# A change to a kernel

A Trainium2 kernel in raw Bass. Each change is traced through the code before it is run; then its result is given, and at the end why.

## The inputs

From the reference program:

~~~python
kernel_name = 'mk_perceiver_d1_seqx_r8_d2a0ea'
~~~

The reference program's inputs, by name, type and shape:

~~~text
x: float32 [128, 32, 128]
ctx_768: float32 [128, 257, 96]
L0_xattn_Wq: float32 [128, 1024]
L0_xattn_Wk: float32 [96, 1024]
L0_xattn_Wv: float32 [96, 1024]
L0_xattn_Wo: float32 [1024, 128]
L0_xattn_bo: float32 [128]
L0_attn_mix_k: float32 [1, 1, 128]
L0_attn_mix_v: float32 [1, 1, 128]
L0_attn_mix_r: float32 [1, 1, 128]
L0_attn_W_key: float32 [128, 128]
L0_attn_W_value: float32 [128, 128]
L0_attn_W_receptance: float32 [128, 128]
L0_attn_W_output: float32 [128, 128]
L0_attn_time_decay: float32 [16]
L0_attn_time_first: float32 [16]
L0_ffn_Wr: float32 [8, 128]
L0_ffn_br: float32 [8]
L0_ffn_W1: float32 [8, 512, 128]
L0_ffn_b1: float32 [8, 512]
L0_ffn_W2: float32 [8, 128, 512]
L0_ffn_b2: float32 [8, 128]
~~~

## The kernel

This version passes the check below. Parts that the changes do not touch are left out, as marked.

~~~python
from contextlib import ExitStack
import concourse.bass as bass
from concourse import mybir
ALU = mybir.AluOpType
ACT = mybir.ActivationFunctionType
AX = mybir.AxisListType
F32 = mybir.dt.float32
F16 = mybir.dt.float16
I32 = mybir.dt.int32
U32 = mybir.dt.uint32
P = 128
EPS = 1e-5
FMAX = 3.4028234663852886e38
def wait(eng, sem, value):
    if isinstance(value, int) and value <= 0:
        return
    eng.wait_ge(sem, value)
class Chain:
    def __init__(self, eng, sem):
        self.eng, self.sem, self.base, self.count = eng, sem, 0, 0
# ... lines 21 to 29 left out
def perceiver_layer_kernel(nc, x, ctx, ctxT, WqT, WkT, WvT, Wo, bo, mixT, W4T, WrT, br, W1T, b1T_d, W2T, b2, out):
    B, N, C = x.shape
    _, M, CC = ctx.shape
    HD = WqT.shape[0]
    H = 16
    D = HD // H
    SCALE = float(D) ** -0.5
    TOK = B * N
    G = TOK // P
    GB = P // N
    QT = H * N // P
    Q = H * N
    MC = M // P
    LAST = M - 1
    assert M == MC * P + 1 and Q == 512
    NP2 = 2
    CH = 8
    CT = G // CH
    SEQ = CT * GB
    T = CT * P
    E = WrT.shape[1]
    FF = W1T.shape[2]
    FC = FF // P
    HS = C // H
    R3 = 3
    MG = 2
    MS = MG * GB
    MT = MG * P
    MCH = G // MG
    LR = R3 * QT
    RW = C + 3
    NT = G + E
    UN = 4
# ... lines 63 to 65 left out
    top = ExitStack()
    def sb(name, shape, dt=F32):
        return top.enter_context(nc.sbuf_tensor(name, shape, dt))
# ... lines 69 to 75 stand in the diff
        one = sb("one", [P, 1])
        ident = sb("ident", [P, P], F16)
# ... lines 78 to 84 left out
        stats2 = sb("stats2", [P, MG, 6])
        mv = sb("mv", [P, MG, 2])
# ... lines 87 to 93 left out
        GQ = G // NQ
# ... lines 95 to 99 left out
        xn2 = sb("xn2", [P, MG, C])
        xT33 = sb("xT33", [P, MS, N + 1])
        dx = sb("dx", [P, MT])
        mdx = sb("mdx", [P, 2, MT])
        xm = sb("xm", [P, 2, MT])
        ek = sb("ek", [P, MT])
        er = sb("er", [P, MT])
        er1 = sb("er1", [P, MT])
        esum = sb("esum", [P, MT])
        ekv = sb("ekv", [P, MT])
# ... lines 110 to 118 left out
        oT = sb("oT", [P, MT])
        w2T = sb("w2T", [P, 4, C])
        wka = sb("wka", [P, C])
        wkb = sb("wkb", [P, C])
# ... lines 123 to 130 left out
        blk = sb("blk", [P, P])
# ... lines 132 to 147 left out
        s_abl = sem("s_abl")
        s_xn1 = sem("s_xn1")
        s_x1T = sem("s_x1T")
        s_x1h = sem("s_x1h")
        s_x1l = sem("s_x1l")
# ... lines 153 to 183 stand in the diff
        s_y = sem("s_y")
        s_res = sem("s_res")
# ... lines 186 to 189 left out
        s_m = {n: sem("m_" + n) for n in ("w", "zero", "stat", "mv", "rs", "rs2", "xd", "xn", "xT", "xc", "k", "v", "r", "ek", "er", "er1", "sum",
                                          "esum", "dx", "mdx", "xm", "ekv", "fab", "cs", "st", "scl", "sst", "dn", "num", "dm",
                                          "rec", "o", "y", "res", "stat3")}
# ... lines 193 to 212 left out
        def asb(name, shape, dt=F32):
            return arena.enter_context(nc.sbuf_tensor(name, shape, dt))
        x1h = asb("x1h", [P, TOK], F16)
        x1l = asb("x1l", [P, TOK], F16)
# ... lines 217 to 219 left out
        Bhi = asb("Bhi", [CC, H, C], F16)
        Blo = asb("Blo", [CC, H, C], F16)
        raw = asb("raw", [P, NP2, GB, MC, CC])
        NC8 = NP2 * GB
        chi = asb("chi", [P, NC8, MC, CC], F16)
        clo = asb("clo", [P, NC8, MC, CC], F16)
        c256 = asb("c256", [P, CC])
        c256h = asb("c256h", [P, CC], F16)
# ... lines 228 to 245 stand in the diff
        warena = ExitStack()
        wqT = warena.enter_context(nc.sbuf_tensor("wqT", [P, H // 2, P], F32))
        wkT = warena.enter_context(nc.sbuf_tensor("wkT", [P, H // 2, CC], F32))
        wvT = warena.enter_context(nc.sbuf_tensor("wvT", [P, H // 2, CC], F32))
        wo_r = warena.enter_context(nc.sbuf_tensor("wo_r", [P, H // 2, C], F32))
# ... lines 251 to 253 left out
        def lsb(name, shape, dt=F32):
            return late.enter_context(nc.sbuf_tensor(name, shape, dt))
# ... lines 256 to 280 left out
        before = lsb("before", [P, G, E])
        slot = lsb("slot", [P, G, E])
        gt = lsb("gt", [P, E, G])
        tiles = lsb("tiles", [P, E])
# ... lines 285 to 298 left out
        hh = lsb("hh", [P, UN, FC, P], F16)
        hl = lsb("hl", [P, UN, FC, P], F16)
        yb = lsb("yb", [P, UN, C + 1])
        yout = lsb("yout", [P, UN, C])
        idx = lsb("idx", [P, UN], U32)
# ... lines 304 to 310 stand in the diff
        ctx_main = ctx[:, 0:MC * P, :].rearrange("b (p s) c -> p b s c", s=MC)
        def heads(buf, k):
# ... lines 313 to 330 stand in the diff
                    last = nc.tensor.matmul(bank[b][0:CC, hh * P:(hh + 1) * P], w[:, h, :], a[:, tok],
                                            start=(k == 0), stop=(k == 2))
# ... lines 333 to 361 stand in the diff
        def exists(n, last=B):
            return not isinstance(n, int) or 0 <= n < last
        def pe_step(it, j):
# ... lines 365 to 416 stand in the diff
            if n == 5:
                wait(nc.scalar, s_w2, 32)
                nc.scalar.activation(nlw[:, :], dcy, ACT.Exp).then_inc(s_texp, 1)
                wait(nc.scalar, s_m["zero"], 5)
            if n == 7:
                wait(nc.scalar, s_tdve, 2)
                wait(nc.scalar, s_tab, 1)
# ... lines 424 to 433 stand in the diff
                if k % GQ == 0:
                    nc.vector.wait_ge(s_x[k // GQ], 16)
                nc.vector.bn_stats(stats[:, k, :], X[:, k, :]).then_inc(s_ln, 1)
            for k in groups:
                nc.vector.wait_ge(s_ln, k + 1)
                nc.vector.bn_aggr(mv1[:, k, :], stats[:, k, :]).then_inc(s_mv1, 1)
        def dve_norm1(u):
            wait(nc.vector, s_x1T, u - 1)
            wait(nc.vector, s_rst1, u // 2 + 1)
            for t in range(CT):
                k = CT * u + t
                last = nc.vector.tensor_scalar(xn[:, u % 2, t, :], X[:, k, :], mv1[:, k, 0:1], rst1[:, k:k + 1],
                                               ALU.subtract, ALU.mult)
            last.then_inc(s_xn1, 1)
        def dve_early(n):
            n = n_static(n)
            if n in (0, 1):
                dve_moments1(range(GQ + CT * n, GQ + CT * n + CT))
            if n in (4, 6):
                dve_moments1(range(2 * GQ + CT * (n - 4) // 2, 2 * GQ + CT * (n - 4) // 2 + CT))
            if n in (8, 10):
                dve_moments1(range(3 * GQ + CT * (n - 8) // 2, 3 * GQ + CT * (n - 8) // 2 + CT))
            if n is not None and n + 1 in UNIT:
                dve_norm1(UNIT[n + 1])
            if n == 5:
                wait(nc.vector, s_w2, 32)
                nc.vector.tensor_scalar(omm[:, :], mix[:, 0:1], -1.0, 1.0, ALU.mult, ALU.add).then_inc(s_tdve, 1)
                wait(nc.vector, s_texp, 1)
                nc.vector.tensor_scalar(nlw2[:, :], nlw[:, :], -1.0, None, ALU.mult).then_inc(s_tdve, 1)
                wait(nc.vector, s_tdve, 2)
                nc.vector.tensor_scalar(wka[:, :], w2T[:, 0, :], mix[:, 0:1], None, ALU.mult).then_inc(s_m["w"], 1)
                nc.vector.tensor_scalar(wkb[:, :], w2T[:, 0, :], omm[:, :], None, ALU.mult).then_inc(s_m["w"], 1)
            if n == 7:
                wait(nc.vector, s_texp, 2)
                nc.vector.reciprocal(iap[:, :], apw[:, :]).then_inc(s_tdve, 1)
# ... lines 469 to 483 stand in the diff
        def pool_rstd1(q):
            sl = slice(GQ * q, GQ * (q + 1))
# ... lines 486 to 528 left out
        def pe_mix_free(it, j):
            prev = n_static(it)
            prev = None if prev is None else 8 * it + j - 1
            if prev is not None and -1 <= prev < 3:
                wait(nc.tensor, s_abl, 6 + prev)
            if prev in UNIT:
                wait(nc.tensor, s_x1l, UNIT[prev] + 1)
            if j == 0 and chunk(it, 2) is not None:
# ... lines 537 to 720 stand in the diff
                wait(nc.vector, s_m["res"], it - 2)
        def dve_stat(it, j, g, jj, gp):
            if jj == 1 and exists(g - 2, G):
                nc.vector.bn_stats(stats2[:, gp, :],
                                   X[:, bass.ds(g - 2, 1), :].rearrange("p o c -> p (o c)")).then_inc(s_m["stat"], 1)
# ... lines 726 to 757 left out
        def dve_mix_b(it, j):
            if j in (3, 4) and chunk(it, 2) is not None:
                dve_scans(it - 2, j - 3, 1)
            if j == -1 and chunk(it, 3) is not None:
                c = it - 3
                wait(nc.vector, s_m["o"], c)
                wait(nc.vector, s_m["sst"], 2 * c + 2)
                nc.vector.scalar_tensor_tensor(num[:, :], ekv[:, :], nlw[:, 1:2], sst[:, 0, :], ALU.mult, ALU.add)\
                    .then_inc(s_m["num"], 1)
                wait(nc.vector, s_m["rec"], c)
                wait(nc.vector, s_m["er1"], c + 1)
                wait(nc.vector, s_m["dn"], c + 1)
                nc.vector.scalar_tensor_tensor(denm[:, :], den[:, :], 1e-6, er1[:, :], ALU.max, ALU.mult)\
                    .then_inc(s_m["dm"], 1)
        def dve_mix_c(it, j):
            if j == 0 and chunk(it, 3) is not None:
                c = it - 3
                wait(nc.vector, s_m["o"], c)
                wait(nc.vector, s_m["dm"], c + 1)
                nc.vector.reciprocal(rec[:, :], denm[:, :]).then_inc(s_m["rec"], 1)
        def dve_mix_end(it, j):
            if j == 5 and chunk(it, 3) is not None:
# ... lines 780 to 786 stand in the diff
                wait(nc.vector, s_m["fab"], 2 * c)
# ... lines 788 to 794 stand in the diff
                                    one[:, 0:1].unsqueeze(2).broadcast_to([P, MC, CC]), ALU.mult)\
                .then_inc(s_chi, 1)
# ... lines 797 to 832 stand in the diff
                c = it - 1
                r = 6 * c
                wait(nc.gpsimd, s_m["mv"], MG * (c + 1))
                wait(nc.gpsimd, s_m["xn"], c)
                nc.gpsimd.tensor_tensor(vep[:, :], mv[:, :, 1], consts[:, 0, 0:MG], ALU.add).then_inc(s_m["rs"], 1)
# ... lines 838 to 915 left out
        def time(a):
            return a.rearrange("p (s n) -> p s n", n=N)
# ... lines 918 to 950 left out
        def dve_norm(i, par, s):
            for t in range(CT):
                k = CT * i + t
                last = nc.vector.tensor_scalar(xn[:, par, t, :], X[:, bass.ds(k, 1), :].rearrange("p o c -> p (o c)"),
# ... lines 955 to 957 left out
        def pe_norm_T(par, b, s):
            for t in range(CT):
                last = nc.tensor.transpose(bank[b][:, t * P:(t + 1) * P], xn[:, par, t, :], identf[:, :])
            last.then_inc(s, 1)
        @block.sync
        def _(sp):
            GX = G // NQ
            def load_x(i):
# ... lines 966 to 978 stand in the diff
            sp.dma_start(wkT[:, :, :], WkT.rearrange("(a p) c -> p a c", p=P)).then_inc(s_w, 16)
            sp.dma_start(wqT[:, :, :], WqT.rearrange("(a p) c -> p a c", p=P)).then_inc(s_w, 16)
            sp.dma_start(c256[:, :], ctx[:, LAST, :]).then_inc(s_c256, 16)
# ... lines 982 to 992 left out
            sp.dma_start(mix[:, :], mixT).then_inc(s_w2, 16)
            sp.wait_ge(s_zd, 16 * R3)
            sp.wait_ge(s_raw0, 2)
            load_z(0, 0)
            load_z(1, 1)
# ... lines 998 to 1015 stand in the diff
            sp.dma_start(b2b[:, :, 0:C], b2.rearrange("(o e) d -> o e d", o=1).broadcast_to([P, E, C])).then_inc(s_w3, 16)
            sp.wait_ge(s_ftab, 8)
            sp.dma_start(sorted_rows.rearrange("(t p) c -> p t c", p=P),
                         fill[:, :].unsqueeze(1).broadcast_to([P, NT, RW])).then_inc(s_fill, 16)
# ... lines 1020 to 1036 left out
        def _(pool):
# ... lines 1038 to 1051 left out
            nc.gpsimd.tensor_copy(c256h[:, :], c256[:, :]).then_inc(s_ch, 1)
# ... lines 1053 to 1067 stand in the diff
            nc.gpsimd.memset(onesh[:, :], 1.0).then_inc(s_ftab, 1)
# ... lines 1069 to 1110 left out
        def _(act):
            for k in range(4):
                act.wait_ge(s_ab, k + 1)
# ... lines 1114 to 1122 stand in the diff
            drain_mix(act_step)
# ... lines 1124 to 1159 left out
        def _(pe):
# ... lines 1161 to 1163 left out
            for k in range(4):
                for a in range(4):
                    lo, pair = (k % 2) * D, k // 2 * 4 + a
                    last = nc.tensor.matmul(bank[4 + k][:, a * CC:(a + 1) * CC], wqT[lo:lo + D, pair, :],
# ... lines 1168 to 1171 left out
            pe_norm_T(0, 3, s_x1T)
            pe_warm(6)
            pe.wait_ge(s_abl, 4)
            pe.wait_ge(s_x1l, 1)
# ... lines 1176 to 1182 stand in the diff
                if i < CH:
                    pe.wait_ge(s_f["xn"], i + 1)
                    wait(pe, s_f["xc"], i - 1)
                    pe_norm_T(i % 2, 4 * (i % 2), s_f["xT"])
                if i:
# ... lines 1188 to 1190 left out
                    for t in range(CT):
                        last = nc.tensor.matmul(bank[1 + 4 * (k % 2)][:, t * E:(t + 1) * E],
# ... lines 1193 to 1231 left out
        def _(dve):
            dve_moments1(range(GQ))
            for k in range(4):
                dve.wait_ge(s_abh, k + 1)
                nc.vector.scalar_tensor_tensor(heads(Alo, k), bank[4 + k][:, 0:4 * CC].rearrange("p (a c) -> p a c", a=4),
                                               SCALE, heads(Ahi, k), ALU.mult, ALU.subtract).then_inc(s_abl, 1)
# ... lines 1238 to 1245 stand in the diff
            dve.wait_ge(s_rst1, NQ)
# ... lines 1247 to 1336 left out
def kernel(**inputs):
# ... lines 1338 to 1343 left out
    B, M, CC = ctx.shape
    C = given['x'].shape[2]
    main = ctx[:, :M - 1].reshape(B, (M - 1) // 2, 2, CC).transpose(0, 3, 2, 1).reshape(B, CC, M - 1)
    w1, w2 = given['L0_ffn_W1'], given['L0_ffn_W2']
    E, FF, _ = w1.shape
    FC = FF // C
# ... lines 1350 to 1372 left out
~~~

## The check

Each version is built for the chip and then run in the instruction-level simulator with its race detector on. The run must end, and the outputs must be finite and agree with the reference within bounds. A version can fail by a data race, a semaphore race, a deadlock, NaN or inf, wrong values, a read of memory that it has not written, or a refusal by the build. The simulator fills memory that was never written with NaN and refuses most reads of bytes that still belong to an earlier tile.

## Change 1, to the kernel above

~~~diff
--- before.py
+++ after.py
@@ -69,7 +69,9 @@
     def sem(name):
         return top.enter_context(nc.semaphore(name))
     with top:
-        bank = [top.enter_context(nc.psum_tensor(f"bank{i}", [P, 512], F32)) for i in range(8)]
+        quad = top.enter_context(nc.psum_tensor("quad", [P, 4, 512], F32))
+        bank = [quad[:, i, :] for i in range(4)]
+        bank += [top.enter_context(nc.psum_tensor(f"bank{i}", [P, 512], F32)) for i in range(4, 8)]
         R = sb("R", [P, G, RW])
         X = R[:, :, 0:C]
         identf = sb("identf", [P, P])
@@ -153,31 +155,28 @@
         s_bo = sem("s_bo")
         s_raw0 = sem("s_raw0")
         s_ctx = [sem(f"s_ctx{i}") for i in range(NP2)]
+        s_ctxT = [sem(f"s_ctxT{i}") for i in range(NP2)]
         s_chi = sem("s_chi")
         s_clo = sem("s_clo")
         s_c256 = sem("s_c256")
         s_ch = sem("s_ch")
         s_zd = sem("s_zd")
-        s_ctxT = [sem(f"s_ctxT{i}") for i in range(NP2)]
-        s_cTh = sem("s_cTh")
         s_z = [sem(f"s_z{i}") for i in range(NP2)]
-        s_cT = sem("s_cT")
         s_q = sem("s_q")
-        s_qh = sem("s_qh")
-        s_ql = sem("s_ql")
+        s_qf = sem("s_qf")
         s_S = sem("s_S")
         s_nmax = sem("s_nmax")
         s_exp = sem("s_exp")
         s_rs = sem("s_rs")
-        s_pn = sem("s_pn")
+        s_p4 = sem("s_p4")
+        s_Ph = sem("s_Ph")
+        s_Pl = sem("s_Pl")
+        s_go = sem("s_go")
+        s_T = [sem(f"s_T{i}") for i in range(NP2)]
         s_ehi = sem("s_ehi")
         s_elo = sem("s_elo")
         s_left = sem("s_left")
         s_L12 = sem("s_L12")
-        s_T = [[sem(f"s_T{par}{h}") for h in range(2)] for par in range(NP2)]
-        s_go = sem("s_go")
-        s_Ph = sem("s_Ph")
-        s_Pl = sem("s_Pl")
         s_PV = sem("s_PV")
         s_Oh = sem("s_Oh")
         s_Ol = sem("s_Ol")
@@ -228,18 +227,15 @@
         c256l = asb("c256l", [P, CC], F16)
         rawT = asb("rawT", [CC, NP2, GB, M])
         Z = asb("Z", [P, NP2, GB, QT, CC], F16)
-        MP = M + 1
-        cT = asb("cT", [CC, 4, 2, MP], F16)
-        qh = asb("qh", [CC, NP2, GB, Q], F16)
-        ql = asb("ql", [CC, NP2, GB, Q], F16)
+        qf = asb("qf", [CC, NP2, GB, Q])
         nmax = asb("nmax", [P, NP2, QT])
         sums = asb("sums", [P, NP2, QT])
         rsum = asb("rsum", [P, NP2, QT])
-        Pe = asb("Pe", [P, NP2, QT, M])
-        Pn = asb("Pn", [P, NP2, QT, M])
+        p4 = asb("p4", [P, NP2, QT])
         e12p = asb("e12p", [P, NP2, P], F16)
-        PHL = asb("PHL", [P, NP2, 2, 2, 2, MC * P], F16)
-        PT = asb("PT", [P, NP2, 2, 2 * 2 * MC, P], F16)
+        MK = MC * P
+        PHL = asb("PHL", [P, NP2, QT, 2, MK], F16)
+        PT = asb("PT", [P, NP2, QT * 2 * MC, P], F16)
         L12 = asb("L12", [P, NP2, P], F16)
         Oh = asb("Oh", [CC, NP2, H, P], F16)
         Ol = asb("Ol", [CC, NP2, H, P], F16)
@@ -304,7 +300,6 @@
         late.close()
         bankh = [b[:, :].bitcast(F16) for b in bank]
         zdram = nc.dram_tensor("last_rows", [R3, B, CC], F16, kind="Internal").ap()
-        SB = (0, 1, 2, 0)
         xt_dram = x.rearrange("(g b) n c -> (b n) g c", b=GB)
         out_rows = out.rearrange("b n c -> (b n) c")
         sorted_rows = nc.dram_tensor("sorted_rows", [NT * P, RW], F32, kind="Internal").ap()
@@ -313,18 +308,15 @@
             return buf[:, :, :].rearrange("p (q two) c -> p two q c", two=2)[:, k % 2, 4 * (k // 2):4 * (k // 2) + 4, :]
         def where(it, j):
             return 8 * it + j, 2 * it + j // GB, j % GB, (j // GB) % NP2
-        def pe_scores(n, par, b, s4, tiles):
-            wait(nc.tensor, s_cTh, n + 1)
-            wait(nc.tensor, s_cT, n + 1)
-            for t in tiles:
-                wait(nc.tensor, s_exp, QT * n + 1 if t == 3 else QT * (n - 1) + (t or 3) + 1)
-                for k, (w, c) in enumerate(((qh, 0), (qh, 1), (ql, 0))):
-                    last = nc.tensor.matmul(bank[SB[t]][:, 0:M], w[:, par, b, t * P:(t + 1) * P],
-                                            cT[:, s4, c, 0:M], start=(k == 0), stop=(k == 2))
-                last.then_inc(s_S, 1)
+        def pe_scores(n, gpar, b, turns):
+            wait(nc.tensor, s_ctxT[gpar], 16 * turns)
+            for t in range(QT):
+                wait(nc.tensor, s_Pl, QT * (n - 1) + t + 1)
+                nc.tensor.matmul(bank[t][:, 0:M], qf[:, gpar, b, t * P:(t + 1) * P], rawT[:, gpar, b, :],
+                                 start=True, stop=True).then_inc(s_S, 1)
         QB = (0, 1, 2, 3)
-        def pe_q(k, c, tok, b=3, free=None):
-            wait(nc.tensor, s_ql, k if free is None else free)
+        def pe_q(k, c, tok, b=4, free=None):
+            wait(nc.tensor, s_qf, k if free is None else free)
             for hh in range(QT):
                 h = QT * c + hh
                 for k, (w, a) in enumerate(((Ahi, x1h), (Ahi, x1l), (Alo, x1h))):
@@ -333,29 +325,29 @@
             last.then_inc(s_q, 1)
         def pe_pv(n, par, s8, gp, b, pairs, turns):
             wait(nc.tensor, s_Ol, n)
+            wait(nc.tensor, s_T[par], 16 * turns)
             k = 0
-            for h in range(2):
-                wait(nc.tensor, s_T[par][h], 16 * turns)
             for w, hl in ((chi, 0), (clo, 0), (chi, 1)):
                 for c in range(MC):
-                    p = PT[:, par, :, :, :].rearrange("p h (l t c) r -> p h l t c r", l=2, t=2)
-                    nc.tensor.matmul(bank[6][0:CC, :], w[:, s8, c, :], p[:, :, hl, :, c, :], start=(k == 0), stop=False)
+                    p = PT[:, par, :, :].rearrange("p (t l c) r -> p t l c r", t=QT, l=2)[:, :, hl, c, :]
+                    nc.tensor.matmul(bank[5][0:CC, :], w[:, s8, c, :], p, start=(k == 0), stop=False)
                     k += 1
             wait(nc.tensor, s_L12, n + 1)
             if b == 0:
                 wait(nc.tensor, s_z[gp], 16 * QT * pairs)
             for t in range(QT):
-                last = nc.tensor.matmul(bank[6][0:CC, t * P:(t + 1) * P], Z[:, gp, b, t, :], L12[:, par, :],
+                last = nc.tensor.matmul(bank[5][0:CC, t * P:(t + 1) * P], Z[:, gp, b, t, :], L12[:, par, :],
                                         start=False, stop=(t == QT - 1))
             last.then_inc(s_PV, 1)
-        def pe_y(n, part, par):
-            wait(nc.tensor, s_res, n - 5)
+        def pe_y(n, part, par, groups):
+            if part == 0:
+                wait(nc.tensor, s_res, groups)
             if n_static(n) == 5:
                 wait(nc.tensor, s_abl, 8)
             for h in range(part * QT, part * QT + QT):
                 for k, (o, w) in enumerate(((Oh, Bhi), (Oh, Blo), (Ol, Bhi))):
-                    last = nc.tensor.matmul(bank[7][:, 512 - C:512], o[:, par, h, :], w[:, h, :],
-                                            start=(h == part * QT and k == 0), stop=(h == part * QT + QT - 1 and k == 2))
+                    last = nc.tensor.matmul(bank[7][:, 0:C], o[:, par, h, :], w[:, h, :],
+                                            start=(h == 0 and k == 0), stop=(h == H - 1 and k == 2))
             last.then_inc(s_y, 1)
         def n_static(n):
             return n if isinstance(n, int) else None
@@ -365,52 +357,52 @@
             n, g, jj, gp = where(it, j)
             if exists(n + 1):
                 if (j + 1) % GB == 0:
-                    wait(nc.tensor, s_ql, n + 5)
-                pe_scores(n + 1, ((j + 1) // GB) % NP2, (j + 1) % GB, (j + 1) % 4, (0, 1, 2))
-            if exists(n + 5):
+                    wait(nc.tensor, s_qf, n + 5)
+                pe_scores(n + 1, ((j + 1) // GB) % NP2, (j + 1) % GB, it + 1 + (j + 1) // NC8)
+            if exists(n):
                 pe_mix_free(it, j)
-                pe_q(n + 5, (j + 1) % GB, bass.ds(P * (g + 1 + (jj + 1) // GB), P))
-            if exists(n + 1):
-                pe_scores(n + 1, ((j + 1) // GB) % NP2, (j + 1) % GB, (j + 1) % 4, (3,))
+                wait(nc.tensor, s_elo, n + 1)
+                wait(nc.tensor, s_L12, n)
+                nc.tensor.transpose(bankh[6][:, 1024 - P:1024], e12p[:, n_par(j), :], ident[:, :]).then_inc(s_left, 1)
             if exists(n - 1):
                 pe_pv(n - 1, (j - 1) % NP2, (j - 1) % NC8, ((j - 1) // GB) % NP2, (j - 1) % GB,
                       it + 1 + (j - 1) // NC8, 4 * it + (j - 1) // 2 + 1)
+            if exists(n + 5):
+                pe_q(n + 5, (j + 1) % GB, bass.ds(P * (g + 1 + (jj + 1) // GB), P))
             if exists(n - 5):
                 if jj == 1:
                     wait(nc.tensor, s_Ol, GB * g)
-                wait(nc.tensor, s_L12, n if n_static(n) is None else min(n, B))
-                pe_y(n, (jj + 3) % GB, gp if jj == 0 else 1 - gp)
+                pe_y(n, (jj + 3) % GB, gp if jj == 0 else 1 - gp, g - 1)
             if exists(n):
-                wait(nc.tensor, s_elo, n + 1)
-                wait(nc.tensor, s_L12, n)
-                nc.tensor.transpose(bankh[7][:, 0:P], e12p[:, n_par(j), :], ident[:, :]).then_inc(s_left, 1)
+                wait(nc.tensor, s_L12, n + 1)
             pe_mix(it, j, n)
             pe_early(n)
         def chunk(it, back):
             c = it - back
             return c if exists(c, MCH) else None
-        UNIT = {4: 1, 6: 2, 8: 3, 10: 4, 12: 5, 14: 6, 20: 7}
+        UNIT = {4: 1, 6: 2, 8: 3, 10: 4, 12: 5, 13: 6, 14: 7}
         def pe_early(n):
             n = n_static(n)
             if n is not None and -1 <= n < 3:
                 k = n + 1
-                wait(nc.tensor, s_ql, n + 6)
+                wait(nc.tensor, s_abl, 4 + k)
                 wait(nc.tensor, s_wvo, 32)
                 for a in range(4):
                     lo, pair = (k % 2) * D, k // 2 * 4 + a
-                    last = nc.tensor.matmul(bank[3][0:CC, a * C:(a + 1) * C], wvT[lo:lo + D, pair, :],
+                    last = nc.tensor.matmul(bank[6][0:CC, a * C:(a + 1) * C], wvT[lo:lo + D, pair, :],
                                             wo_r[lo:lo + D, pair, :], start=True, stop=True)
                 last.then_inc(s_ab, 1)
             if n in UNIT:
-                wait(nc.tensor, s_ql, n + 6)
+                wait(nc.tensor, s_abl, 8)
+                wait(nc.tensor, s_x1l, UNIT[n])
                 wait(nc.tensor, s_xn1, UNIT[n] + 1)
-                pe_norm_T(UNIT[n] % 2, 3, s_x1T)
+                pe_norm_T(UNIT[n] % 2, 6, s_x1T)
         def act_early(n):
             n = n_static(n)
             if n is not None and -1 <= n < 3:
                 k = n + 1
                 wait(nc.scalar, s_ab, 5 + k)
-                nc.scalar.activation(heads(Bhi, k), bank[3][0:CC, :].rearrange("p (a c) -> p a c", a=4), ACT.Copy)\
+                nc.scalar.activation(heads(Bhi, k), bank[6][0:CC, :].rearrange("p (a c) -> p a c", a=4), ACT.Copy)\
                     .then_inc(s_abh, 1)
             if n in UNIT:
                 act_x1h(UNIT[n])
@@ -424,10 +416,10 @@
                 nc.scalar.activation(apw[:, :], tt[:, :], ACT.Exp, scale=nlw2[:, 0:1]).then_inc(s_texp, 1)
         def act_x1h(u):
             wait(nc.scalar, s_x1T, u + 1)
-            nc.scalar.activation(x1h[:, T * u:T * (u + 1)], bank[3][:, :], ACT.Copy).then_inc(s_x1h, 1)
+            nc.scalar.activation(x1h[:, T * u:T * (u + 1)], bank[6 if u else 3][:, :], ACT.Copy).then_inc(s_x1h, 1)
         def dve_x1l(u):
             wait(nc.vector, s_x1h, u + 1)
-            nc.vector.tensor_tensor(x1l[:, T * u:T * (u + 1)], bank[3][:, :], x1h[:, T * u:T * (u + 1)],
+            nc.vector.tensor_tensor(x1l[:, T * u:T * (u + 1)], bank[6 if u else 3][:, :], x1h[:, T * u:T * (u + 1)],
                                     ALU.subtract).then_inc(s_x1l, 1)
         def dve_moments1(groups):
             for k in groups:
@@ -469,15 +461,13 @@
             if n == 4:
                 wait(nc.vector, s_bo, 1)
             if n == 20:
-                wait(nc.vector, s_bo, 2)
-            if n == 24:
                 wait(nc.vector, s_bo, CH)
         def dve_early_end(n):
             n = n_static(n)
             if n is not None and -1 <= n < 3:
                 k = n + 1
                 wait(nc.vector, s_abh, 5 + k)
-                nc.vector.tensor_tensor(heads(Blo, k), bank[3][0:CC, :].rearrange("p (a c) -> p a c", a=4),
+                nc.vector.tensor_tensor(heads(Blo, k), bank[6][0:CC, :].rearrange("p (a c) -> p a c", a=4),
                                         heads(Bhi, k), ALU.subtract).then_inc(s_abl, 1)
             if n in UNIT:
                 dve_x1l(UNIT[n])
@@ -537,184 +527,158 @@
                 wait(nc.tensor, s_m["xc"], it - 1)
             if j == 1 and chunk(it, 2) is not None:
                 wait(nc.tensor, s_m["ek"], it - 1)
-            if j == 6 and chunk(it, 3) is not None:
-                wait(nc.tensor, s_m["res"], it - 2)
-            if j == -1 and chunk(it, 4) is not None:
-                wait(nc.tensor, s_m["res"], it - 3)
             if j == 2 and chunk(it, 2) is not None:
                 wait(nc.tensor, s_m["esum"], it - 1)
             if j == 3 and chunk(it, 2) is not None:
                 wait(nc.tensor, s_m["ekv"], it - 1)
             if j in (4, 5) and chunk(it, 2) is not None:
                 wait(nc.tensor, s_m["er"], it - 1)
-        def pe_mix_bank(it, j, n):
-            if exists(n + 5):
-                wait(nc.tensor, s_ql, n + 6)
-            else:
-                wait(nc.tensor, s_ql, B)
+            if j == 6 and chunk(it, 3) is not None:
+                wait(nc.tensor, s_m["res"], it - 2)
+            if j == -1 and chunk(it, 4) is not None:
+                wait(nc.tensor, s_m["res"], it - 3)
+        def pe_mix(it, j, n):
+            if not exists(n):
                 pe_mix_free(it, j)
-        def pe_mix(it, j, n):
             if j == -1 and chunk(it, 2) is not None:
                 c = it - 2
-                pe_mix_bank(it, j, n)
                 wait(nc.tensor, s_m["xn"], c + 1)
                 for t in range(MG):
-                    last = nc.tensor.transpose(bank[3][:, t * P:(t + 1) * P], xn2[:, t, :], identf[:, :])
+                    last = nc.tensor.transpose(bank[6][:, t * P:(t + 1) * P], xn2[:, t, :], identf[:, :])
                 last.then_inc(s_m["xT"], 1)
             if j == 0 and chunk(it, 2) is not None:
-                c = it - 2
-                pe_mix_bank(it, j, n)
-                wait(nc.tensor, s_m["xc"], c + 1)
                 if n_static(it) == 2:
                     wait(nc.tensor, s_m["w"], 2)
                     wait(nc.tensor, s_tab, 5)
                     wait(nc.tensor, s_w2, 32)
-                nc.tensor.matmul(bank[3][:, 0:MT], wka[:, :], xT33[:, :, 1:N + 1], start=True, stop=False)
-                nc.tensor.matmul(bank[3][:, 0:MT], wkb[:, :], xT33[:, :, 0:N], start=False, stop=True)\
+                nc.tensor.matmul(bank[6][:, 0:MT], wka[:, :], xT33[:, :, 1:N + 1], start=True, stop=False)
+                nc.tensor.matmul(bank[6][:, 0:MT], wkb[:, :], xT33[:, :, 0:N], start=False, stop=True)\
                     .then_inc(s_m["k"], 1)
             if j == 5 and chunk(it, 3) is not None:
                 c = it - 3
-                pe_mix_bank(it, j, n)
                 wait(nc.tensor, s_m["o"], c + 1)
                 for t in range(MG):
-                    last = nc.tensor.matmul(bank[3][:, t * P:(t + 1) * P], oT[:, t * P:(t + 1) * P],
+                    last = nc.tensor.matmul(bank[6][:, t * P:(t + 1) * P], oT[:, t * P:(t + 1) * P],
                                             w2T[:, 3, :], start=True, stop=True)
                 last.then_inc(s_m["y"], 1)
             if j == 1 and chunk(it, 2) is not None:
-                c = it - 2
-                pe_mix_bank(it, j, n)
-                wait(nc.tensor, s_m["ek"], c + 1)
-                nc.tensor.matmul(bank[3][:, 0:MT], blk[:, :], ek[:, :], start=True, stop=True).then_inc(s_m["sum"], 1)
+                nc.tensor.matmul(bank[6][:, 0:MT], blk[:, :], ek[:, :], start=True, stop=True).then_inc(s_m["sum"], 1)
             if j == 2 and chunk(it, 2) is not None:
-                c = it - 2
-                pe_mix_bank(it, j, n)
-                wait(nc.tensor, s_m["xm"], c + 1)
-                nc.tensor.matmul(bank[3][:, 0:MT], w2T[:, 1, :], xm[:, 0, :], start=True, stop=True).then_inc(s_m["v"], 1)
+                wait(nc.tensor, s_m["xm"], it - 1)
+                nc.tensor.matmul(bank[6][:, 0:MT], w2T[:, 1, :], xm[:, 0, :], start=True, stop=True).then_inc(s_m["v"], 1)
             if j == 3 and chunk(it, 2) is not None:
-                c = it - 2
-                pe_mix_bank(it, j, n)
-                wait(nc.tensor, s_m["xm"], c + 1)
-                nc.tensor.matmul(bank[3][:, 0:MT], w2T[:, 2, :], xm[:, 1, :], start=True, stop=True).then_inc(s_m["r"], 1)
+                nc.tensor.matmul(bank[6][:, 0:MT], w2T[:, 2, :], xm[:, 1, :], start=True, stop=True).then_inc(s_m["r"], 1)
         def n_par(j):
             return j % NP2
         def act_step(it, j):
             n, g, jj, gp = where(it, j)
-            if exists(n):
-                for h in range(2):
-                    wait(nc.scalar, s_T[n_par(j)][h], 16 * (4 * it + j // 2))
-                wait(nc.scalar, s_pn, n + 1)
-                for h in range(2):
-                    nc.scalar.activation(PHL[:, n_par(j), h, 0, :, :], Pn[:, n_par(j), 2 * h:2 * h + 2, 0:MC * P], ACT.Copy)\
+            if exists(n + 1):
+                p = n_par(j + 1)
+                for t in range(QT):
+                    wait(nc.scalar, s_nmax, QT * (n + 1) + t + 1)
+                    nc.scalar.activation(bank[t][:, 0:M], bank[t][:, 0:M], ACT.Exp, bias=nmax[:, p, t:t + 1],
+                                         accum_out=sums[:, p, t:t + 1]).then_inc(s_exp, 1)
+                wait(nc.scalar, s_T[p], 16 * (4 * it + (j + 1) // 2))
+                for t in range(QT):
+                    if t % 2 == 0:
+                        wait(nc.scalar, s_rs, 2 * (n + 1) + t // 2 + 1)
+                    nc.scalar.activation(PHL[:, p, t, 0, :], bank[t][:, 0:MK], ACT.Identity, scale=rsum[:, p, t:t + 1])\
                         .then_inc(s_Ph, 1)
-            for t in range(QT):
-                if t == 2 and exists(n + 4):
-                    if (j + 4) % GB == 0:
-                        wait(nc.scalar, s_ctxT[((j + 4) // GB) % NP2],
-                             16 * (it + 1 + ((j + 4) // GB - ((j + 4) // GB) % NP2) // NP2))
-                    act_cT(n + 4, (j + 4) % 4, ((j + 4) // GB) % NP2, (j + 4) % GB)
-                if exists(n + 1):
-                    if t == 0:
-                        wait(nc.scalar, s_elo, n)
-                    wait(nc.scalar, s_nmax, QT * (n + 1) + t + 1)
-                    nc.scalar.activation(Pe[:, n_par(j + 1), t, :], bank[SB[t]][:, 0:M], ACT.Exp,
-                                         bias=nmax[:, n_par(j + 1), t:t + 1],
-                                         accum_out=sums[:, n_par(j + 1), t:t + 1]).then_inc(s_exp, 1)
-                if t == 2 and exists(n + 5):
-                    act_q(n + 5, (gp + 1 + (jj + 1) // GB) % NP2, (j + 1) % GB)
+            if exists(n + 5):
+                act_q(n + 5, (gp + 1 + (jj + 1) // GB) % NP2, (j + 1) % GB)
+            act_mix(it, j)
             if exists(n - 1):
                 if (j - 1) % GB == 0:
                     wait(nc.scalar, s_y, GB * (g - 1))
                 wait(nc.scalar, s_PV, n)
                 nc.scalar.activation(Oh[:, ((j - 1) // GB) % NP2, :, ((j - 1) % GB) * N:((j - 1) % GB + 1) * N],
-                                     bank[6][0:CC, :].rearrange("p (h t) -> p h t", h=H), ACT.Copy).then_inc(s_Oh, 1)
-            act_mix(it, j)
+                                     bank[5][0:CC, :].rearrange("p (h t) -> p h t", h=H), ACT.Copy).then_inc(s_Oh, 1)
             act_early(n)
-        def act_cT(n, s4, par, b):
-            wait(nc.scalar, s_S, QT * (n - 3))
-            nc.scalar.activation(cT[:, s4, 0, 0:M], rawT[:, par, b, :], ACT.Copy).then_inc(s_cTh, 1)
         def act_mix(it, j):
             if j == -1 and chunk(it, 2) is not None:
                 c = it - 2
                 wait(nc.scalar, s_m["k"], c)
                 wait(nc.scalar, s_m["xm"], c)
                 wait(nc.scalar, s_m["xT"], c + 1)
-                nc.scalar.activation(xT33[:, :, 1:N + 1], time(bank[3][:, 0:MT]), ACT.Copy).then_inc(s_m["xc"], 1)
+                nc.scalar.activation(xT33[:, :, 1:N + 1], time(bank[6][:, 0:MT]), ACT.Copy).then_inc(s_m["xc"], 1)
             if j == 0 and chunk(it, 2) is not None:
                 c = it - 2
                 wait(nc.scalar, s_m["ekv"], c)
                 wait(nc.scalar, s_m["k"], c + 1)
-                nc.scalar.activation(ek[:, :], bank[3][:, 0:MT], ACT.Exp).then_inc(s_m["ek"], 1)
+                nc.scalar.activation(ek[:, :], bank[6][:, 0:MT], ACT.Exp).then_inc(s_m["ek"], 1)
             if j == 1 and chunk(it, 2) is not None:
                 c = it - 2
                 wait(nc.scalar, s_m["dn"], c)
                 wait(nc.scalar, s_m["fab"], 2 * c)
                 wait(nc.scalar, s_m["sum"], c + 1)
-                nc.scalar.activation(esum[:, :], bank[3][:, 0:MT], ACT.Copy).then_inc(s_m["esum"], 1)
+                nc.scalar.activation(esum[:, :], bank[6][:, 0:MT], ACT.Copy).then_inc(s_m["esum"], 1)
             if j == 3 and chunk(it, 2) is not None:
                 c = it - 2
                 wait(nc.scalar, s_m["er1"], c)
                 wait(nc.scalar, s_m["r"], c + 1)
-                nc.scalar.activation(er[:, :], bank[3][:, 0:MT], ACT.Exp, scale=-1.0).then_inc(s_m["er"], 1)
+                nc.scalar.activation(er[:, :], bank[6][:, 0:MT], ACT.Exp, scale=-1.0).then_inc(s_m["er"], 1)
                 wait(nc.scalar, s_m["dm"], c)
                 wait(nc.scalar, s_m["er"], c + 1)
                 nc.scalar.activation(er1[:, :], er[:, :], ACT.Copy, bias=1.0).then_inc(s_m["er1"], 1)
         def q_view(buf, par, c):
             return buf[:, par, :, c * P:(c + 1) * P].rearrange("p b (h t) -> p h b t", h=QT)
-        def act_q(k, par, c, b=3):
+        def act_q(k, par, c, b=4):
             wait(nc.scalar, s_q, k + 1)
             wait(nc.scalar, s_S, QT * (k - c) - QT * GB)
-            nc.scalar.activation(q_view(qh, par, c), bank[b][0:CC, :].rearrange("p (h b t) -> p h b t", h=QT, b=GB),
-                                 ACT.Copy).then_inc(s_qh, 1)
-        def dve_q(k, par, c, b=3):
-            wait(nc.vector, s_qh, k + 1)
-            nc.vector.tensor_tensor(q_view(ql, par, c), bank[b][0:CC, :].rearrange("p (h b t) -> p h b t", h=QT, b=GB),
-                                    q_view(qh, par, c), ALU.subtract).then_inc(s_ql, 1)
+            nc.scalar.activation(q_view(qf, par, c), bank[b][0:CC, :].rearrange("p (h b t) -> p h b t", h=QT, b=GB),
+                                 ACT.Copy).then_inc(s_qf, 1)
+        def dve_recip(n, p, pair):
+            wait(nc.vector, s_exp, QT * n + 2 * pair + 2)
+            nc.vector.reciprocal(rsum[:, p, 2 * pair:2 * pair + 2], sums[:, p, 2 * pair:2 * pair + 2]).then_inc(s_rs, 1)
         def dve_step(it, j):
             n, g, jj, gp = where(it, j)
-            for kind, t in (("max", 0), ("max", 1), ("low", 0), ("max", 2), ("low", 1), ("max", 3)):
-                if kind == "low" and exists(n):
-                    wait(nc.vector, s_Ph, 2 * n + t + 1)
-                    nc.vector.tensor_tensor(PHL[:, n_par(j), t, 1, :, :], Pn[:, n_par(j), 2 * t:2 * t + 2, 0:MC * P],
-                                            PHL[:, n_par(j), t, 0, :, :], ALU.subtract).then_inc(s_Pl, 1)
-                if t == 3:
+            p = n_par(j + 1)
+            for t in range(QT):
+                if exists(n + 1):
+                    wait(nc.vector, s_S, QT * (n + 1) + t + 1)
+                    nc.vector.tensor_reduce(nmax[:, p, t:t + 1], bank[t][:, 0:M], AX.X, ALU.max, negate=True)\
+                        .then_inc(s_nmax, 1)
+                if t == 1:
                     dve_stat_waits(it, j, n, g, jj)
-                if kind == "max" and exists(n + 1):
-                    wait(nc.vector, s_S, QT * (n + 1) + t + 1)
-                    nc.vector.tensor_reduce(nmax[:, n_par(j + 1), t:t + 1], bank[SB[t]][:, 0:M], AX.X, ALU.max,
-                                            negate=True).then_inc(s_nmax, 1)
             dve_stat(it, j, g, jj, gp)
+            if exists(n):
+                wait(nc.vector, s_PV, n - 1)
+                wait(nc.vector, s_left, n + 1)
+                nc.vector.tensor_copy(L12[:, n_par(j), :], bankh[6][:, 1024 - P:1024]).then_inc(s_L12, 1)
+            if exists(n + 1):
+                wait(nc.vector, s_ehi, n)
+                dve_recip(n + 1, p, 0)
             dve_mix_a(it, j)
+            if exists(n + 1):
+                dve_recip(n + 1, p, 1)
+                wait(nc.vector, s_elo, n)
+                wait(nc.vector, s_rs, 2 * (n + 1) + 2)
+                nc.vector.tensor_tensor(p4[:, p, :], quad[:, :, MK], rsum[:, p, :], ALU.mult).then_inc(s_p4, 1)
+                for t in range(QT):
+                    wait(nc.vector, s_Ph, QT * (n + 1) + t + 1)
+                    nc.vector.scalar_tensor_tensor(PHL[:, p, t, 1, :], bank[t][:, 0:MK], rsum[:, p, t:t + 1],
+                                                   PHL[:, p, t, 0, :], ALU.mult, ALU.subtract).then_inc(s_Pl, 1)
+            dve_mix_b(it, j)
+            dve_early(n)
+            dve_mix_c(it, j)
             if jj == 1 and exists(g - 2, G):
                 wait(nc.vector, s_m["stat"], g - 1)
-            if exists(n + 5):
-                dve_q(n + 5, (gp + 1 + (jj + 1) // GB) % NP2, (j + 1) % GB)
-            if jj == 1 and exists(g - 2, G):
-                nc.vector.bn_aggr(mv[:, gp, :], stats2[:, gp, :]).then_inc(s_m["mv"], 1)
-            dve_mix_b(it, j)
-            dve_early(n)
-            if exists(n + 1):
-                wait(nc.vector, s_exp, QT * (n + 2))
-                wait(nc.vector, s_pn, n)
-                nc.vector.reciprocal(rsum[:, n_par(j + 1), :], sums[:, n_par(j + 1), :]).then_inc(s_rs, 1)
-            dve_mix_c(it, j)
-            if exists(n):
-                wait(nc.vector, s_left, n + 1)
-                wait(nc.vector, s_PV, n - 1)
-                nc.vector.tensor_copy(L12[:, n_par(j), :], bankh[7][:, 0:P]).then_inc(s_L12, 1)
-            if exists(n - 5):
-                wait(nc.vector, s_y, n - 4)
-                tile = X[:, bass.ds(g - (2 if jj == 0 else 1), 1), :].rearrange("p o c -> p (o c)")
-                nc.vector.tensor_tensor(tile, tile, bank[7][:, 512 - C:512], ALU.add).then_inc(s_res, 1)
+            if jj == 0 and exists(g - 2, G):
+                wait(nc.vector, s_y, GB * (g - 1))
+                tile = X[:, bass.ds(g - 2, 1), :].rearrange("p o c -> p (o c)")
+                nc.vector.tensor_tensor(tile, tile, bank[7][:, 0:C], ALU.add).then_inc(s_res, 1)
             if exists(n - 1):
                 wait(nc.vector, s_Oh, n)
                 sl = (slice(None), ((j - 1) // GB) % NP2, slice(None), slice(((j - 1) % GB) * N, ((j - 1) % GB + 1) * N))
-                nc.vector.tensor_tensor(Ol[sl], bank[6][0:CC, :].rearrange("p (h t) -> p h t", h=H), Oh[sl],
+                nc.vector.tensor_tensor(Ol[sl], bank[5][0:CC, :].rearrange("p (h t) -> p h t", h=H), Oh[sl],
                                         ALU.subtract).then_inc(s_Ol, 1)
+            if jj == 1 and exists(g - 2, G):
+                nc.vector.bn_aggr(mv[:, gp, :], stats2[:, gp, :]).then_inc(s_m["mv"], 1)
             dve_mix_end(it, j)
             dve_early_end(n)
         def dve_stat_waits(it, j, n, g, jj):
             if jj == 1 and exists(g - 2, G):
-                wait(nc.vector, s_res, GB * (g - 1))
+                wait(nc.vector, s_res, g - 1)
                 wait(nc.vector, s_m["mv"], g - 3)
                 wait(nc.vector, s_m["xd"], it - 1)
             if j == 6 and chunk(it, 3) is not None:
@@ -780,7 +744,7 @@
                 c = it - 3
                 wait(nc.vector, s_m["y"], c + 1)
                 xc = X[:, bass.ds(MG * c, MG), :]
-                nc.vector.tensor_tensor(xc, xc, bank[3][:, 0:MT].rearrange("p (t c) -> p t c", t=MG), ALU.add)\
+                nc.vector.tensor_tensor(xc, xc, bank[6][:, 0:MT].rearrange("p (t c) -> p t c", t=MG), ALU.add)\
                     .then_inc(s_m["res"], 1)
             if j == 2 and chunk(it, 2) is not None:
                 c = it - 2
@@ -788,7 +752,7 @@
                 wait(nc.vector, s_m["num"], c)
                 wait(nc.vector, s_m["ek"], c + 1)
                 wait(nc.vector, s_m["v"], c + 1)
-                nc.vector.tensor_tensor(ekv[:, :], ek[:, :], bank[3][:, 0:MT], ALU.mult).then_inc(s_m["ekv"], 1)
+                nc.vector.tensor_tensor(ekv[:, :], ek[:, :], bank[6][:, 0:MT], ALU.mult).then_inc(s_m["ekv"], 1)
         def pool_prep(n, s8, par, b):
             wait(nc.gpsimd, s_PV, n - 7)
             nc.gpsimd.tensor_tensor(chi[:, s8, :, :], raw[:, par, b, :, :],
@@ -797,36 +761,22 @@
             wait(nc.gpsimd, s_chi, n + 1)
             nc.gpsimd.tensor_tensor(clo[:, s8, :, :], raw[:, par, b, :, :], chi[:, s8, :, :], ALU.subtract)\
                 .then_inc(s_clo, 1)
-        def pool_cT(n, s4, par, b):
-            wait(nc.gpsimd, s_cTh, n + 1)
-            nc.gpsimd.tensor_tensor(cT[:, s4, 1, 0:M], rawT[:, par, b, :], cT[:, s4, 0, 0:M], ALU.subtract)\
-                .then_inc(s_cT, 1)
         def pool_step(it, j):
             n, g, jj, gp = where(it, j)
-            if exists(n + 1):
-                wait(nc.gpsimd, s_rs, n + 2)
-                wait(nc.gpsimd, s_Pl, 2 * n)
-                par = n_par(j + 1)
-                nc.gpsimd.tensor_tensor(Pn[:, par, :, :], Pe[:, par, :, :],
-                                        rsum[:, par, :].unsqueeze(2).broadcast_to([P, QT, M]), ALU.mult)\
-                    .then_inc(s_pn, 1)
-                wait(nc.gpsimd, s_pn, n + 2)
-                wait(nc.gpsimd, s_left, n)
-                lastcol = Pn[:, par, :, LAST:M].rearrange("p t o -> p (t o)")
-                e12 = e12p[:, par, 0:LR].rearrange("p (r t) -> p r t", t=QT)
-                nc.gpsimd.tensor_tensor(e12[:, 0:R3:2, :], lastcol.unsqueeze(1).broadcast_to([P, 2, QT]),
-                                        one[:, 0:1].unsqueeze(2).broadcast_to([P, 2, QT]), ALU.mult).then_inc(s_ehi, 1)
-                wait(nc.gpsimd, s_ehi, n + 2)
-                nc.gpsimd.tensor_tensor(e12[:, 1, :], lastcol, e12[:, 0, :], ALU.subtract).then_inc(s_elo, 1)
             if exists(n + 4):
                 if (j + 4) % GB == 0:
                     wait(nc.gpsimd, s_ctx[((j + 4) // GB) % NP2], 16 * (it + 1 + ((j + 4) // GB - ((j + 4) // GB) % NP2) // NP2))
                 pool_prep(n + 4, (j + 4) % NC8, ((j + 4) // GB) % NP2, (j + 4) % GB)
-                if (j + 4) % GB == 0:
-                    wait(nc.gpsimd, s_ctxT[((j + 4) // GB) % NP2],
-                         16 * (it + 1 + ((j + 4) // GB - ((j + 4) // GB) % NP2) // NP2))
-                pool_cT(n + 4, (j + 4) % 4, ((j + 4) // GB) % NP2, (j + 4) % GB)
             pool_mix(it, j)
+            if exists(n + 1):
+                par = n_par(j + 1)
+                wait(nc.gpsimd, s_left, n)
+                wait(nc.gpsimd, s_p4, n + 2)
+                e12 = e12p[:, par, 0:LR].rearrange("p (r t) -> p r t", t=QT)
+                nc.gpsimd.tensor_tensor(e12[:, 0:R3:2, :], p4[:, par, :].unsqueeze(1).broadcast_to([P, 2, QT]),
+                                        one[:, 0:1].unsqueeze(2).broadcast_to([P, 2, QT]), ALU.mult).then_inc(s_ehi, 1)
+                wait(nc.gpsimd, s_ehi, n + 2)
+                nc.gpsimd.tensor_tensor(e12[:, 1, :], p4[:, par, :], e12[:, 0, :], ALU.subtract).then_inc(s_elo, 1)
             pool_early(n)
         def pool_mix(it, j):
             if j == 5 and chunk(it, 1) is not None:
@@ -966,13 +916,18 @@
                 sp.dma_start(X[:, GX * i:GX * (i + 1), :], xt_dram[:, GX * i:GX * (i + 1), :]).then_inc(s_x[i], 16)
             def load_ctx(g, par):
                 b0 = GB * g
-                wait(sp, s_clo, GB * (g - 1))
-                wait(sp, s_cT, GB * (g - 1))
+                if not isinstance(g, int) or g >= 2:
+                    wait(sp, s_clo, GB * (g - 1))
+                    sp.sem_inc(s_go)
+                    wait(sp, s_S, QT * GB * (g - 1))
+                    sp.sem_inc(s_go)
                 sp.dma_start(rawT[:, par, :, :], ctxT[bass.ds(b0, GB), :, :].rearrange("b c m -> c b m"))\
                     .then_inc(s_ctxT[par], 16)
                 sp.dma_start(raw[:, par, :, 0:MC, :], ctx_main[:, bass.ds(b0, GB), :, :]).then_inc(s_ctx[par], 16)
             def load_z(g, par):
-                wait(sp, s_PV, GB * (g - 1))
+                if not isinstance(g, int) or g >= 2:
+                    wait(sp, s_PV, GB * (g - 1))
+                    sp.sem_inc(s_go)
                 for t in range(QT):
                     sp.dma_start(Z[t:LR:QT, par, :, t, :], zdram[:, bass.ds(GB * g, GB), :]).then_inc(s_z[par], 16)
             load_x(0)
@@ -998,18 +953,18 @@
             def sp_step(it, j):
                 n, g, jj, gp = where(it, j)
                 if exists(n):
+                    p = n_par(j)
                     wait(sp, s_PV, n - 1)
-                    for h in range(2):
-                        wait(sp, s_Pl, 2 * n + h + 1)
-                        sp.sem_inc(s_go)
-                        sp.dma_start(PT[:, n_par(j), h, :, :], PHL[:, n_par(j), h, :, :, :], transpose=True)\
-                            .then_inc(s_T[n_par(j)][h], 16)
+                    sp.sem_inc(s_go)
+                    wait(sp, s_Pl, QT * n + QT)
+                    sp.sem_inc(s_go)
+                    sp.dma_start(PT[:, p, :, :], PHL[:, p, :, :, :], transpose=True).then_inc(s_T[p], 16)
                 if jj == 0 and exists(g + 2, G) and (n_static(n) is None or g >= 0):
                     load_ctx(g + 2, gp)
                 if jj == 1 and exists(g + 1, G) and (n_static(n) is None or g >= 1):
                     load_z(g + 1, 1 - gp)
             pipeline(sp, sp_step)
-            sp.wait_ge(s_res, GB * G)
+            sp.wait_ge(s_res, G)
             sp.dma_start(wrT[:, :], WrT).then_inc(s_small, 16)
             sp.dma_start(b1T[:, :], b1T_d).then_inc(s_small, 16)
             sp.dma_start(brb[:, :], br.rearrange("(o e) -> o e", o=1).broadcast_to([P, E])).then_inc(s_w3, 16)
@@ -1053,15 +1008,12 @@
             pool.wait_ge(s_ch, 1)
             nc.gpsimd.tensor_tensor(c256l[:, :], c256[:, :], c256h[:, :], ALU.subtract).then_inc(s_ch, 1)
             nc.gpsimd.memset(Z[:, :, :, :, :], 0.0).then_inc(s_raw0, 1)
-            for b in range(GB - 1):
-                pool.wait_ge(s_ctxT[0], 16)
-                pool_cT(b, b, 0, b)
             pool.wait_ge(s_ctx[0], 16)
             for b in range(GB - 1):
                 pool_prep(b, b, 0, b)
             pool_bo(0)
             pipeline(nc.gpsimd, pool_step)
-            pool.wait_ge(s_res, GB * G)
+            pool.wait_ge(s_res, G)
             nc.gpsimd.iota(desc[:, :], pattern=[[-1, E]], base=E, channel_multiplier=0,
                            allow_small_or_imprecise_dtypes=True).then_inc(s_m["zero"], 1)
             nc.gpsimd.memset(tri[:, :], 1.0).then_inc(s_ftab, 1)
@@ -1114,9 +1066,6 @@
                 nc.scalar.activation(heads(Ahi, k), bank[4 + k][:, 0:4 * CC].rearrange("p (a c) -> p a c", a=4), ACT.Copy,
                                      scale=SCALE).then_inc(s_abh, 1)
             act_x1h(0)
-            act.wait_ge(s_ctxT[0], 16)
-            for b in range(GB - 1):
-                act_cT(b, b, 0, b)
             for c in range(GB):
                 act_q(c, 0, c, QB[c])
             pipeline(nc.scalar, act_step)
@@ -1176,7 +1125,7 @@
             for c in range(GB):
                 pe_q(c, c, slice(0, P), QB[c], 0)
             pipeline(nc.tensor, pe_step)
-            pe.wait_ge(s_res, GB * G)
+            pe.wait_ge(s_res, G)
             drain_mix(pe_step)
             pe.wait_ge(s_small, 32)
             for i in range(CH + 1):
@@ -1238,8 +1187,6 @@
                 if k == 0:
                     dve_norm1(0)
             dve_x1l(0)
-            for c in range(GB):
-                dve_q(c, 0, c, QB[c])
             pipeline(nc.vector, dve_step)
             drain_mix(dve_step)
             dve.wait_ge(s_m["stat3"], G)
~~~

### Trace

1. Hunks in order.
- `quad` [P,4,512] replaces banks 0-3; `bank[0..3]` become slices of it.
- Semaphores: `s_cTh, s_cT, s_qh, s_ql, s_pn` go; `s_qf, s_p4` come; `s_T` is one per parity.
- SBUF: `cT, qh, ql, Pe, Pn` go; `qf, p4` come; `PHL`/`PT` are laid out t, l, c.
- `pe_scores`: one fp32 matmul per tile, tile t in bank t. q moves to bank 4, PV to 5, mix/left/early to 6, y to `bank[7][:, 0:C]`, accumulated over four steps.
- `UNIT` packs units 6 and 7 into steps 13 and 14; the `s_bo` wait for CH moves from 24 to 20.
- ACT exponentiates in place in PSUM; DVE makes `rsum`, `p4` and the low halves; Pool makes e12 from `p4`.
- SP: one transpose per sample; `load_ctx` waits on `s_S`; tail waits use `s_res` = G.

2. Sizes. Q = 512 and H = 16 give N = 32, GB = 4, NC8 = 8, QT = 4. `bank[3][:, :]` written into T columns gives T = 512 and CT = 4, so G = 32 and B = 128. `quad` is 8 KiB and the four other banks 8 KiB, which is all 16 KiB of a PSUM partition. In SBUF two [4, M] fp32 double buffers and `cT` vanish while `qf` equals `qh` plus `ql`, so space shrinks.

3. Can scores overwrite a live bank? `wait(nc.tensor, s_Pl, QT * (n - 1) + t + 1)` waits for the low half of tile t of the previous sample. That DVE instruction waits `s_Ph`, hence ACT's last read of the bank, and `p4` precedes it on the strictly FIFO DVE. At sample 0 the value is at most 0, but banks 0-3 held the prologue's q; step -1 has (j+1)%GB = 0 and waits `s_qf` 4. Covered.

4. Softmax chain for m = n+1. max waits `s_S` 4m+t+1; Exp waits `s_nmax` 4m+t+1; reciprocal pair 0 waits `s_exp` 4m+2 and pair 1 waits 4m+4. Ph waits `s_rs` 2m+1 or 2m+2; `p4` waits 2m+2, after all in-place Exp writes. `PHL[p]` reuse: `s_T[p]` at 16*(4it+(j+1)//2) equals 16*(m//2), the earlier transposes of that parity. `p4[p]` reuse: `s_elo` n means m-2 has been consumed. The counts agree.

5. New operands. `quad[:, :, MK]` is one PSUM input beside SBUF `rsum`. The low half has one PSUM tensor, a pointer scalar and one SBUF tensor. ACT reads and writes fp32 PSUM. All are legal under the one-PSUM-tensor limit for VectorE in the Trainium skill.

6. Does `p4` collide with ACT? ACT's Ph starts on bank 0 once `s_rs` reaches 2m+1, and DVE's `p4` reads column 256 of all four banks once it reaches 2m+2. Nothing orders that read with Ph. No bytes overlap (columns 0:256 against 256) and both are reads, so it is no data race by bytes. The Trainium skill's PSUM page, however, counts ScalarE-read with VectorE-read of one bank and quadrant as a collision on silicon. Whether the check's detector flags two reads is not shown. This stays open as a risk.

7. Bank 6. In step n, `pe_mix_free` precedes the left transpose. It waits on the last reader: `xc` at j=0, `ek` at 1, `esum` at 2, `ekv` at 3, `er` at 4 and 5, `res` at 6 and -1; `s_abl` 6+prev after early steps; `s_x1l` after UNIT steps. Then `wait(nc.tensor, s_L12, n + 1)` precedes `pe_mix` and `pe_early`. Unit 7 writes at 14 and mix starts at n=15, whose `pe_mix_free` waits `s_x1l` 8. Closed, including the removed `pe_mix_bank`, since q has left that bank.

8. y. Part 0 falls at jj=1 (n=5, g=1): `s_Ol` 4, `s_res` 0. Parts 1 and 2 follow; part 3 at n=8 (jj=0) uses `par = gp`, group 0. DVE at n=8 waits `s_y` 4 and increments `s_res` to 1; step 9 starts group 1 with `s_res` 1. The last part is n=132, g=33, ending at `s_res` = 32 = G. Only one group is open in bank 7, with `start` once. Oh reuse at jj=1 waits `s_y` 4*(g-1). Correct.

9. SP stall: `load_ctx(g+2)` at step 4g waits `s_S` 16(g+1), produced by PE step 4g+2, while SP holds the transpose of 4g+1. Deadlock? PE's scores(4g+3) come first in that step and need Pl(4g+2), from DVE step 4g+1. ACT there needs the transpose of 4g, issued before the load. PE step 4g+1 needs only PV(4g). The chain ends without transpose 4g+1, so it closes. rawT reads wait `s_ctxT` at 16*turns, and a reload follows those reads.

10. q: `act_q` waits `s_S` 4(k-c)-16, the last score of the group that held the `qf` slot; bank 4 waits `s_qf` k. At k=4 the value is 4, and bank 4's earlier A products are covered by `s_abl` 4.

11. Cross-engine order. DVE does `dve_mix_a` before pair 1, and ACT does Ph before `act_mix`. Could `mix_a` wait on `act_mix` of the same step? Its middle is left out. Formerly `pe_mix(n)` waited for `s_ql` n+6, produced after `mix_a(n)`, so in the steady state `mix_a` could not depend on same-step mix results. Pool's e12 now follows `pool_mix`; the printed `mv` wait at j=5 is 2it, met in the same DVE step without e12(n+1). The rest of `pool_mix` is left out.

12. UNIT: norm1(6) moves to DVE step 12 and needs `s_rst1` 4. Moments of quarter 3 finish at step 10. The old order had norm1(6) at 13, with Pool step 13 waiting on that step's later reciprocal, so the Pool work had to lie at step 12 or before. Pool step 12 needs `p4` of DVE step 12, which precedes `dve_early`. No cycle. `s_bo` CH at step 20 depends on left-out Pool code and is not guessed.

13. Transpose order: [4, 2, 256] columns become 16 blocks in t, l, c. `pe_pv` splits them as `(t l c)` with t=QT and l=2, and selects `hl, c`. Output columns t*P+r match the Z matmuls. L12 reuse waits `s_PV` n-1. Values agree.

14. Weighing: every byte conflict and count traced closes. The riskiest new access is `p4` over four banks. Its byte safety rests on `wait(nc.vector, s_rs, 2 * (n + 1) + 2)` and on the `s_Pl` wait before the next scores. The read-against-read bank overlap with Ph is the main way to fail, as B; a hidden Pool wait is second. A pass is expected.

Verdict before the run: it passes the check (chance of passing: 66 in 100).

### Result

The version failed with a data race.

~~~text
PsumBankConflict: PSUM bank conflict (core 0): DVE READ(quad) and the earlier Activation READ(quad) both use PSUM bank 0, partitions 0-31, and nothing orders them: the earlier instruction is Activation instruction #14 and engine DVE is only synchronized with Activation instructions through #13.
Prior Instruction I-2338 : ACT Activation wait:S[s_rs]>=1 out=[dt.float16@PHL_set:[[4096, 128], [1, 256]]] in=[dt.float32@quad_set:[[2048, 128], [1, 256]], 0, dt.float32@rsum_set:[[8, 128], [1, 1]], 0] func=ActivationFunctionType.Identity  update:S[s_Ph]++1
Current Instruction I-11813 : DVE TensorTensor wait:S[s_rs]>=2 out=[dt.float32@p4_set:[[8, 128], [1, 4]]] in=[dt.float32@quad_set+256:[[2048, 128], [512, 4]], dt.float32@rsum_set:[[8, 128], [1, 4]]] op=AluOpType.mult  update:S[s_p4]++1
~~~

## Trying a fix

Step 6 found it: ACT's first high half, released by `s_rs` 1, reads bank 0 unordered with DVE's `p4` read through `quad`, released by `s_rs` 2. ACT must wait for `s_p4` before any high half; a DVE wait on `s_Ph` would hold Pool back longer.

~~~diff
--- before.py
+++ after.py
@@ -580,7 +580,6 @@
                                          accum_out=sums[:, p, t:t + 1]).then_inc(s_exp, 1)
                 wait(nc.scalar, s_T[p], 16 * (4 * it + (j + 1) // 2))
+                wait(nc.scalar, s_p4, n + 2)
                 for t in range(QT):
-                    if t % 2 == 0:
-                        wait(nc.scalar, s_rs, 2 * (n + 1) + t // 2 + 1)
                     nc.scalar.activation(PHL[:, p, t, 0, :], bank[t][:, 0:MK], ACT.Identity, scale=rsum[:, p, t:t + 1])\
                         .then_inc(s_Ph, 1)
~~~

`s_p4` n+2 marks sample n+1's product complete, and that product already waited for both reciprocals, so `rsum` stays covered. DVE reaches it without any high half of that sample, and ACT's third tile already waited past `dve_mix_a`, so no cycle appears. Later low halves wait `s_Ph` bank by bank. Left-out Pool and mix waits, or another bank conflict hidden behind the first, remain the risk. Chance of passing: 82 in 100.

The patched version passed the check.

The run confirms that `wait(nc.scalar, s_p4, n + 2)` cures the bank conflict; it was not run on a chip. ACT gives up the start of tiles 0 and 1 after pair 0, before `dve_mix_a` and pair 1. "ACT must wait" is too strong: a DVE wait for all four of the sample's `s_Ph` increments before the `p4` product would order the pair too. That alternative's effect on Pool was not run.

## Why change 1 failed

The check's rule, shown by the message, is that two engines' accesses to one PSUM bank and partition group need an order, reads included. Before the change `Exp` was the last reader of a score bank, chained behind the max by `s_nmax`; later steps read `Pe` and `Pn` in SBUF.

Results on a chip can be harmed: the Trainium skill's PSUM page measured ScalarE-read against VectorE-read of one bank and quadrant, at disjoint columns too, as `PSUM_COLLISION` with mostly wrong data when the streams overlap. At t = 2 both engines waited for the same increment, so overlap is plausible; not run.

The trace in hindsight. Step 6 found the very pair, said that nothing orders it, and cited the measured collision of two reads. It then set this aside: "Whether the check's detector flags two reads is not shown." The step left the pair as an open risk only. The page that it cited counts reads against reads as a hardware error, so the missing order was a finding for every sample, first at sample 0.

Step 14 named the bank overlap as the main way to fail, yet expected a pass: it called the access byte-safe by the `s_rs` wait and the `s_Pl` wait. Byte safety was true and beside the point, since the `s_rs` wait orders `p4` after DVE's own reciprocals, and so after the Exp writes, but not against the Ph reads, and the `s_Pl` wait holds only the next scores.

The second risk, Pool's e12 after `pool_mix`, stands unchanged in the patched version, so it produced no failure in the check. The other counts recomputed here, such as 16(g+1) in step 9 and n = 132 in step 8, hold.

To carry over. When one instruction is made to read or write several PSUM banks at once, check for every bank that each other engine's access to it in the same 32-partition quadrants, reads and disjoint columns included, is ordered by waits; disjoint columns do not settle it.
